# Fourier-domain causal mixing, two layer norms and a gated feed-forward block

A Trainium2 kernel in raw Bass, and a series of changes to it. Each change is traced through the code, then its result is given.

The kernel runs four batches of 512 rows, each as four 128-row tiles, through a Fourier-domain mixing layer and a gated feed-forward layer in twelve column blocks. TensorE multiplies and transposes into eight PSUM banks. ScalarE and VectorE move results out, mostly as a high and a low part, and GpSimd takes SBUF-only arithmetic such as weight rounding. While the feed-forward blocks of one batch run, the pieces of the next batch's mixing layer are placed between them. Each engine has a `Line`, a list of entries run in the order in which they were appended; an entry waits for the semaphore counts of earlier entries, and each named DMA stream has its own semaphore.

## The inputs

The reference program's inputs, by name, type and shape:

~~~text
L0_attn_x: float32 [4, 512, 512]
L0_attn_W_q: float32 [512, 512]
L0_attn_W_kv: float32 [512, 512]
L0_attn_W_o: float32 [512, 512]
L0_ffn_gate_w: float32 [512, 1536]
L0_ffn_up_w: float32 [512, 1536]
L0_ffn_down_w: float32 [1536, 512]
L0_ffn_gate_scale: float32 [1536]
L0_ffn_up_scale: float32 [1536]
L0_ffn_down_scale: float32 [512]
~~~

## The kernel

This version passes the check below.

~~~python
import numpy as np
import concourse.bass as bass
from concourse import mybir
from contextlib import ExitStack
F32 = mybir.dt.float32
F32R = mybir.dt.float32r
F16 = mybir.dt.float16
BF16 = mybir.dt.bfloat16
U16 = mybir.dt.uint16
ALU = mybir.AluOpType
ACT = mybir.ActivationFunctionType
AX = mybir.AxisListType
P = 128
NB = 4
NT = 4
KT = 4
D = 512
NI = 12
NH = 16
HD = 32
EPS = 1e-5
def constants():
    n = np.arange(HD)[:, None]
    j = np.arange(16)[None, :]
    ang = 2.0 * np.pi * n * j / HD
    alt = np.where(n[:, 0] % 2 == 0, 1.0, -1.0)
    fre, fim = np.sqrt(2.0) * np.cos(ang), -np.sqrt(2.0) * np.sin(ang)
    fre[:, 0], fim[:, 0] = 1.0, alt
    ire, iim = np.cos(ang) / HD, -np.sin(ang) / HD
    ire[:, 0], iim[:, 0] = 1.0 / HD, alt / HD
    fwd = np.zeros((P, 2, 64))
    inv = np.zeros((P, 2, 2, P))
    for h in range(4):
        r = slice(HD * h, HD * h + HD)
        fwd[r, 0, 16 * h:16 * h + 16] = fre
        fwd[r, 1, 16 * h:16 * h + 16] = fim
        for par in range(2):
            c = 16 * (4 * par + h)
            inv[r, par, 0, c:c + 16] = ire
            inv[r, par, 1, c:c + 16] = iim
    ident = np.eye(P)
    tri = np.triu(np.ones((P, P)))
    ones = np.ones((P, P))
    return (np.concatenate([fwd.reshape(P, -1), ident], 1).astype(np.float32),
            np.concatenate([inv.reshape(P, -1), tri, ones], 1).astype(np.float32))
class Line:
    def __init__(self, sem):
        self.sem, self.n, self.q = sem, 0, []
    def do(self, fn, *after, mark=True):
        self.q.append((fn, after, mark))
        if mark:
            self.n += 1
        return (self.sem, self.n)
    def run(self, eng):
        for fn, after, mark in self.q:
            for sem, value in after:
                eng.wait_ge(sem, value)
            ins = fn(eng)
            if mark:
                ins.then_inc(self.sem, 1)
def build(nc, x, xT, w_q, w_kv, woT, gate_w, up_w, down_w, gs_d, us_d, ds_d, cst_d, cst2_d, out):
    ctx = ExitStack()
    with ctx:
        def sb(name, shape, dt):
            return ctx.enter_context(nc.sbuf_tensor(name, shape, dt))
        def sem(name):
            return ctx.enter_context(nc.semaphore(name))
        cst = sb("cst", [P, 256], F32)
        gu = sb("gu", [P, 3, 8, 512], F16)
        dw = sb("dw", [P, NI, 512], F32R)
        wf = sb("wf", [P, 2, 2, KT, 512], F32R)
        wo = sb("wo", [P, 2, KT, 512], F32R)
        xTr = sb("xTr", [P, 2, 512], F32)
        xTs = sb("xTs", [P, 2, KT, 512], F32R)
        qk = sb("qk", [P, NT, 2, 512], F32)
        ks = sb("ks", [P, 2, NT, 512], F16)
        tu = sb("tu", [P, 2, 512], F32)
        pT = sb("pT", [P, 2, 512], F32R)
        h = sb("h", [P, 2, NT, 512], F32)
        hT = sb("hT", [P, 2, 2, KT, 512], F16)
        fu = sb("fu", [P, 2, 2, 512], F32R)
        sl = sb("sl", [P, 2, 512], F32)
        ff = sb("ff", [P, 2, 512], F32)
        ds = sb("ds", [P, 512], F32)
        gs = sb("gs", [P, NI], F32)
        us = sb("us", [P, NI], F32)
        tr16 = sb("tr16", [P, 2, P], F16)
        mq = sb("mq", [P, 3, 512], BF16)
        bst = sb("bst", [P, 8, 6], F32)
        mv1 = sb("mv1", [P, NT, 2], F32)
        mv2 = sb("mv2", [P, NT, 2], F32)
        S = sb("S", [P, NT, 32], F32)
        E, Q, y0, ya, yy = (sb(n, [P, NT, 33], F32) for n in ("E", "Q", "y0", "ya", "yy"))
        rv = sb("rv", [P, NT], F32)
        sc = sb("sc", [P, NT, 32], F32)
        E2 = sb("E2", [P, 5, NT], F32)
        wst = sb("wst", [P, 8, 6], F32)
        wmv = sb("wmv", [P, 8, 2], F32)
        fwd = cst[:, 0:128].rearrange("p (a c) -> p a c", a=2)
        ident = cst[:, 128:256]
        cst2 = sl[:, :, :].rearrange("p a n -> p (a n)")[:, 0:768]
        inv = cst2[:, 0:512].rearrange("p (a c) -> p a c", a=4)
        stage = hT[:, 1, :, :, :].rearrange("p a k n -> p (a k n)").bitcast(F32).rearrange("p (s n) -> p s n", s=4)
        raw = [hT[:, 0, :, :, :].rearrange("p a k n -> p (a k n)").bitcast(F32).rearrange("p (s n) -> p s n", s=4),
               gu[:, 1, :, :].rearrange("p k n -> p (k n)").bitcast(F32).rearrange("p (s n) -> p s n", s=4)]
        woR = gu[:, 2, :, :].rearrange("p k n -> p (k n)").bitcast(F32).rearrange("p (s n) -> p s n", s=4)
        def bank(name):
            return ctx.enter_context(nc.psum_tensor(name, [P, 512], F32))
        bd = [bank(f"bd{i}") for i in range(NT)]
        bg, bu = bank("bg"), bank("bu")
        ba = [bank("ba0"), bank("ba1")] + [bg, bu] + bd
        pe, act, dve, pool = (Line(sem(n)) for n in ("s_pe", "s_act", "s_dve", "s_pool"))
        sp = Line(sem("s_sp"))
        sent = {}
        def dma(dst, src, name, *after, on=None):
            if name not in sent:
                sent[name] = [sem("d_" + name), 0]
            s = sent[name]
            s[1] += 16
            (on or sp).do(lambda e: e.dma_start(dst, src).then_inc(s[0], 16), *after, mark=False)
            return (s[0], s[1])
        a_free = [[] for _ in ba]
        a_next, a_banks = [0], [8]
        def a_bank():
            i = a_next[0] % a_banks[0]
            a_next[0] += 1
            return i
        xtr_free = [[], []]
        xts_read = []
        t_xts = {}
        t_xtr = {}
        def load_xT(b, k):
            slot = k % 2
            src = xT[P * k:P * k + P, D * b:D * b + D]
            if b == 0:
                t_xtr[b, k] = dma(h[:, 1, k, :], src, f"x1{k}")
            else:
                t_xtr[b, k] = dma(xTr[:, slot, :], src, f"xtr{slot}", *xtr_free[slot])
        def split_xT(b, k, on=pool):
            src = h[:, 1, k, :] if b == 0 else xTr[:, k % 2, :]
            hi = act.do(lambda e: e.activation(xTs[:, 0, k, :], src, ACT.Copy), t_xtr[b, k], *xts_read)
            lo = on.do(lambda e: e.tensor_tensor(xTs[:, 1, k, :], src, xTs[:, 0, k, :].bitcast(F32), ALU.subtract), hi)
            if b == 0:
                h_free[1].append([hi, lo])
            else:
                xtr_free[k % 2] = [hi, lo]
            t_xts[b, k] = lo
        t_x = {}
        h_free = [[], []]
        t_mv1 = {}
        mv1_read = []
        def load_x(b):
            for t in range(NT):
                after = h_free[b % 2][t] if h_free[b % 2] else ()
                t_x[b, t] = dma(h[:, b % 2, t, :], x[D * b + P * t:D * b + P * t + P, :], f"x{b % 2}{t}", *after)
        def stats1(b, t):
            st = dve.do(lambda e: e.bn_stats(bst[:, t, :], h[:, b % 2, t, :]), t_x[b, t])
            t_mv1[b, t] = dve.do(lambda e: e.bn_aggr(mv1[:, t, :], bst[:, t, :]), st)
        qk_free = {}
        t_S = {}
        t_qk = {}
        sq_free = [[], []]
        t_sq = {}
        def round_one(b):
            if b == 0:
                rnd(pool)
                expo()
        def qk_piece(b, t):
            for w in range(2):
                qk_mm(b, t, w)
                qk_sum(b, t, w)
                if (t, w) != (NT - 1, 1):
                    round_one(b - 1)
        def qk_mm(b, t, w):
            i = a_bank()
            first = True
            for k in range(KT):
                for part_x, part_w in ((0, 0), (0, 1), (1, 0)):
                    after = a_free[i] if first else []
                    if part_x == part_w:
                        after = after + [t_xts[b, k], t_wf[w, k]]
                    last = k == KT - 1 and part_x == 1
                    pe_t = pe.do(lambda e, w=w, k=k, part_x=part_x, part_w=part_w, first=first, last=last, i=i: e.matmul(
                        ba[i][:, :], xTs[:, part_x, k, P * t:P * t + P], wf[:, w, part_w, k, :],
                        start=first, stop=last), *after, mark=last)
                    first = False
            t_sq[b, t, w] = act.do(lambda e, i=i, w=w: e.activation(tu[:, w, :], ba[i][:, :], ACT.Square), pe_t, *sq_free[w])
            cp = act.do(lambda e, i=i, w=w: e.activation(qk[:, t, w, :], ba[i][:, :], ACT.Copy),
                        *qk_free.get((t, w), []))
            a_free[i] = [cp]
            t_qk[b, t, w] = cp
            if t == NT - 1:
                xts_read[:] = [pe_t]
        def qk_sum(b, t, w):
            v = tu[:, w, :].rearrange("p (a c j) -> p c a j", a=2, c=NH)
            red = dve.do(lambda e: e.tensor_reduce(S[:, t, NH * w:NH * w + NH], v, AX.XY, ALU.add), t_sq[b, t, w])
            sq_free[w] = [red]
            t_S[b, t] = red
        def refined_rsqrt(e_ap, q_ap, y_ap, a_ap, out_ap, ready, meanwhile=lambda: None):
            sq = act.do(lambda e: e.activation(q_ap, e_ap, ACT.Sqrt), ready)
            meanwhile()
            r = dve.do(lambda e: e.reciprocal(y_ap, q_ap), sq)
            a = dve.do(lambda e: e.scalar_tensor_tensor(out=a_ap, in0=y_ap, scalar=-0.5, in1=y_ap,
                                                        op0=ALU.mult, op1=ALU.mult), r)
            b = dve.do(lambda e: e.tensor_tensor(a_ap, a_ap, e_ap, ALU.mult), a)
            return dve.do(lambda e: e.scalar_tensor_tensor(out=out_ap, in0=a_ap, scalar=1.5, in1=y_ap,
                                                           op0=ALU.add, op1=ALU.mult), b)
        t_sc = {}
        def norm_piece(b, ts, meanwhile=lambda: None):
            g = slice(ts[0], ts[-1] + 1)
            n = len(ts)
            ve = dve.do(lambda e: e.tensor_scalar(E[:, g, 0], mv1[:, g, 1], EPS, None, ALU.add), t_mv1[b, ts[-1]])
            r = dve.do(lambda e: e.reciprocal(rv[:, g], E[:, g, 0]), ve)
            ss = dve.do(lambda e: e.tensor_tensor(E[:, g, 1:33], S[:, g, :], rv[:, g].unsqueeze(2).broadcast_to([P, n, 32]),
                                                  ALU.mult), r, t_S[b, ts[-1]])
            y = refined_rsqrt(E[:, g, :], Q[:, g, :], y0[:, g, :], ya[:, g, :], yy[:, g, :], ss, meanwhile)
            m = dve.do(lambda e: e.tensor_tensor(sc[:, g, :], yy[:, g, 1:33], yy[:, g, 0:1].broadcast_to([P, n, 32]),
                                                 ALU.mult), y)
            for t in ts:
                t_sc[b, t] = m
        t_qn = {}
        t_ks = {}
        ks_free = {}
        def head_scale(t, w):
            return sc[:, t, NH * w:NH * w + NH].unsqueeze(1).unsqueeze(3).broadcast_to([P, 2, NH, 16])
        def split_heads(ap):
            return ap.rearrange("p (a c j) -> p a c j", a=2, c=NH)
        t_kn = {}
        t_carry = {}
        def scale_kv(b, t):
            kn = dve.do(lambda e: e.tensor_tensor(split_heads(qk[:, t, 1, :]), split_heads(qk[:, t, 1, :]),
                                                  head_scale(t, 1), ALU.mult), t_sc[b, t], t_qk[b, t, 1])
            t_kn[b, t] = kn
            if b == 0 or t == 0:
                split_kv(b, t)
        def split_kv(b, t):
            ready = t_kn[b, t]
            if (b, t) in t_carry:
                ready = pool.do(lambda e: e.tensor_tensor(qk[0:1, t, 1, :], qk[0:1, t, 1, :], qk[0:1, t - 1, 1, :], ALU.add),
                                ready, t_carry[b, t])
            hi = act.do(lambda e: e.activation(ks[:, 0, t, :], qk[:, t, 1, :], ACT.Copy), ready, *ks_free.get(t, []))
            t_ks[b, t] = pool.do(lambda e: e.tensor_tensor(ks[:, 1, t, :], qk[:, t, 1, :], ks[:, 0, t, :], ALU.subtract), hi)
        def scale_q(b, t, on=dve):
            t_qn[b, t] = on.do(lambda e: e.tensor_tensor(split_heads(qk[:, t, 0, :]), split_heads(qk[:, t, 0, :]),
                                                         head_scale(t, 0), ALU.mult), t_sc[b, t], t_qk[b, t, 0])
        t_p = {}
        tu_free = [[], []]
        t_c = {}
        t_read = {}
        def tri_piece(b, t):
            tri_mm(b, t)
            product(b, t)
        def tri_mm(b, t):
            i = a_bank()
            tiles = range(t + 1) if b == 0 else (t,)
            for s in tiles:
                for part in range(2):
                    first, last = s == tiles[0] and part == 0, s == t and part == 1
                    c = pe.do(lambda e, s=s, part=part, first=first, last=last: e.matmul(
                        ba[i][:, :], tr16[:, 0 if s == t else 1, :], ks[:, part, s, :], start=first, stop=last),
                        *(([*a_free[i]] + [t_ks[b, t], t_tr16]) if first else []), mark=last)
            if b > 0 or t == NT - 1:
                for s in tiles:
                    ks_free[s] = [c]
            t_c[b, t] = (i, c)
            t_read[b, t] = []
            if b > 0 and t < NT - 1:
                row = act.do(lambda e: e.activation(qk[96:128, t, 1, :], ba[i][96:128, :], ACT.Copy), c)
                t_read[b, t] = [row]
                t_carry[b, t + 1] = dma(qk[0:1, t, 1, :], qk[127:128, t, 1, :], "carry", row, on=act)
        def product(b, t):
            i, c = t_c[b, t]
            qn = qk[:, t, 0, :]
            own = b > 0 or t == 2
            buf = tu if own else ff
            T, U = buf[:, 0, :], buf[:, 1, :]
            tt = dve.do(lambda e: e.tensor_tensor(T, qn, ba[i][:, :], ALU.mult), c, t_qn[b, t], *t_read[b, t],
                        *tu_free[own], *(sq_free[0] + sq_free[1] if own else []))
            dve.do(lambda e: e.tensor_tensor(U[:, 0:256], qn[:, 0:256], ba[i][:, 256:512], ALU.mult))
            u = dve.do(lambda e: e.tensor_tensor(U[:, 256:512], qn[:, 256:512], ba[i][:, 0:256], ALU.mult))
            a_free[i] = [u]
            r = pool.do(lambda e: e.tensor_tensor(qn[:, 0:256], T[:, 0:256], T[:, 256:512], ALU.subtract), u)
            m = pool.do(lambda e: e.tensor_tensor(qn[:, 256:512], U[:, 0:256], U[:, 256:512], ALU.add))
            z = pool.do(lambda e: e.tensor_copy(split_heads(qn)[:, :, :, 0], split_heads(T)[:, :, :, 0]), r, m)
            tu_free[own] = [z]
            if own:
                sq_free[:] = [[z], [z]]
            t_p[b, t] = z
        pTs = [pT[:, :, :], fu[:, 0, :, :], fu[:, 1, :, :]]
        pT_free = [[], [], []]
        pT_next, pT_bufs = [0], [3]
        pT_at = {}
        t_pT = {}
        def pt_piece(b, t):
            i = a_bank()
            for j in range(KT):
                tp = pe.do(lambda e, j=j: e.transpose(ba[i][:, P * j:P * j + P], qk[:, t, 0, P * j:P * j + P], ident),
                           *([*a_free[i], t_p[b, t]] if j == 0 else []), mark=j == KT - 1)
            qk_free[t, 0] = [tp]
            n = pT_next[0] % pT_bufs[0]
            pT_next[0] += 1
            pT_at[b, t] = n
            dst = pTs[n]
            hi = act.do(lambda e: e.activation(dst[:, 0, :], ba[i][:, :], ACT.Copy), tp, *pT_free[n])
            lo = dve.do(lambda e: e.tensor_tensor(dst[:, 1, :], ba[i][:, :], dst[:, 0, :].bitcast(F32), ALU.subtract), hi)
            a_free[i] = [lo]
            t_pT[b, t] = lo
        t_h = {}
        t_mv2 = {}
        def o_piece(b, t):
            i = a_bank()
            first = True
            src = pTs[pT_at[b, t]]
            for j in range(KT):
                for part_p, part_w in ((0, 0), (0, 1), (1, 0)):
                    last = j == KT - 1 and part_p == 1
                    o = pe.do(lambda e, j=j, part_p=part_p, part_w=part_w, first=first, last=last: e.matmul(
                        ba[i][:, :], src[:, part_p, P * j:P * j + P], wo[:, part_w, j, :], start=first, stop=last),
                        *(([*a_free[i], t_pT[b, t]] + t_wo) if first else []), mark=last)
                    first = False
            pT_free[pT_at[b, t]] = [o]
            hh = h[:, b % 2, t, :]
            t_h[b, t] = dve.do(lambda e: e.tensor_tensor(hh, ba[i][:, :], hh, ALU.add), o, t_x[b, t])
            a_free[i] = [t_h[b, t]]
            st = dve.do(lambda e: e.bn_stats(bst[:, 4 + t, :], hh), t_h[b, t])
            t_mv2[b, t] = dve.do(lambda e: e.bn_aggr(mv2[:, t, :], bst[:, 4 + t, :]), st)
        t_r2 = {}
        def ln2_piece(b, ts, meanwhile=lambda: None):
            g = slice(ts[0], ts[-1] + 1)
            ve = dve.do(lambda e: e.tensor_scalar(E2[:, 0, g], mv2[:, g, 1], EPS, None, ALU.add), t_mv2[b, ts[-1]])
            r = refined_rsqrt(E2[:, 0, g], E2[:, 1, g], E2[:, 2, g], E2[:, 3, g], E2[:, 4, g], ve, meanwhile)
            for t in ts:
                t_r2[b, t] = r
        t_hT = {}
        hT_free = [[], []]
        t_hn = {}
        def hn_piece(b, t):
            hn = qk[:, t, 1, :]
            t_hn[b, t] = dve.do(lambda e: e.tensor_scalar(hn, h[:, b % 2, t, :], mv2[:, t, 0:1], E2[:, 4, t:t + 1],
                                                          ALU.subtract, ALU.mult), t_r2[b, t], t_ks[b, NT - 1])
        def ht_piece(b, t):
            i = a_bank()
            for k in range(KT):
                tp = pe.do(lambda e, k=k: e.transpose(ba[i][:, P * k:P * k + P], qk[:, t, 1, P * k:P * k + P], ident),
                           *([*a_free[i], t_hn[b, t]] if k == 0 else []), mark=k == KT - 1)
            qk_free[t, 1] = [tp]
            src = ba[i][:, :].rearrange("p (k n) -> p k n", k=KT)
            hi_ap = hT[:, b % 2, 0, :, P * t:P * t + P]
            lo_ap = hT[:, b % 2, 1, :, P * t:P * t + P]
            hi = act.do(lambda e: e.activation(hi_ap, src, ACT.Copy), tp, *hT_free[b % 2])
            lo = dve.do(lambda e: e.tensor_tensor(lo_ap, src, hi_ap, ALU.subtract), hi)
            a_free[i] = [lo]
            t_hT[b, t] = lo
        t_silu = {}
        t_f = {}
        ff_free = [[], []]
        ff_next = [0]
        pending = []
        g_free, u_free = [], []
        fu_free = [[], []]
        t_fu = {}
        def gu_piece(b, i):
            nonlocal g_free, u_free
            c, col = i // 4, P * (i % 4)
            n = b * NI + i
            for w, bk, free in ((0, bg, g_free), (1, bu, u_free)):
                for k in range(KT):
                    for part in range(2):
                        first, last = k == 0 and part == 0, k == KT - 1 and part == 1
                        m = pe.do(lambda e, w=w, bk=bk, k=k, part=part, first=first, last=last: e.matmul(
                            bk[:, :], gu[:, c, 4 * w + k, col:col + P], hT[:, b % 2, part, k, :], start=first, stop=last),
                            *((free + [t_hT[b, t] for t in range(NT)] + t_gu[c]) if first else []), mark=last)
                if w == 0:
                    tg = m
                else:
                    tu_ = m
            if i == NI - 1:
                hT_free[b % 2] = [tu_]
            s = sl[:, n % 2, :]
            r = ff_next[0] % 2
            ff_next[0] += 1
            f = ff[:, r, :]
            si = act.do(lambda e: e.activation(s, bg[:, :], ACT.Silu, scale=gs[:, i:i + 1]), tg, t_sc_load,
                        *([t_f[n - 2]] if n >= 2 else wo_raw_read))
            g_free = [si]
            t_f[n] = dve.do(lambda e: e.scalar_tensor_tensor(out=f, in0=bu[:, :], scalar=us[:, i:i + 1], in1=s,
                                                             op0=ALU.mult, op1=ALU.mult), tu_, si, *ff_free[r])
            u_free = [t_f[n]]
            pending.append((n, r, f))
        def fu_at(n):
            return (pT[:, :, :], pT_free[0]) if n == NB * NI - 1 else (fu[:, n % 2, :, :], fu_free[n % 2])
        def split_f():
            n, r, f = pending.pop()
            dst, free = fu_at(n)
            hi = act.do(lambda e: e.activation(dst[:, 0, :], f, ACT.Copy), t_f[n], *free)
            lo = dve.do(lambda e: e.tensor_tensor(dst[:, 1, :], f, dst[:, 0, :].bitcast(F32), ALU.subtract), hi)
            ff_free[r] = [hi, lo]
            t_fu[n] = lo
        d_free = [[] for _ in range(NT)]
        t_d = {}
        def d_piece(b, i):
            for t in range(NT):
                d_tile(b, i, t)
            fu_free[i % 2] = [t_d[NT - 1]]
        def d_tile(b, i, t):
            n = b * NI + i
            src = fu_at(n)[0]
            for part in range(2):
                t_d[t] = pe.do(lambda e, part=part: e.matmul(
                    bd[t][:, :], src[:, part, P * t:P * t + P], dw[:, i, :],
                    start=i == 0 and part == 0, stop=i == NI - 1 and part == 1),
                    *([t_fu[n]] + t_dw[i] + (d_free[t] if i == 0 else []) if part == 0 else []), mark=part == 1)
        t_y = {}
        def fin_scale(b, t):
            r = ff_next[0] % 2
            ff_next[0] += 1
            y = ff[:, r, :]
            m = dve.do(lambda e: e.tensor_tensor(y, bd[t][:, :], ds[:, :], ALU.mult), t_d[t], t_sc_load, *ff_free[r])
            d_free[t] = [m]
            t_y[b, t] = (r, y, m)
        def fin_add(b, t, on):
            r, y, m = t_y[b, t]
            hh = h[:, b % 2, t, :]
            a = on.do(lambda e: e.tensor_tensor(hh, y, hh, ALU.add), m)
            ff_free[r] = [a]
            h_free[b % 2][t:t + 1] = [[dma(out[D * b + P * t:D * b + P * t + P, :], hh, f"o{b % 2}{t}", a)]]
        def fin_piece(b):
            h_free[b % 2] = [[] for _ in range(NT)]
            for t in range(NT):
                fin_scale(b, t)
                fin_add(b, t, pool)
        chunks = []
        for c in range(3):
            for w, src in ((0, gate_w), (1, up_w)):
                for k in range(KT):
                    chunks.append((src[P * k:P * k + P, 512 * c:512 * c + 512], gu[:, c, 4 * w + k, :], c, None))
            for i in range(4 * c, 4 * c + 4):
                chunks.append((down_w[P * i:P * i + P, :], dw[:, i, :], c, i))
        t_gu = {c: [] for c in range(3)}
        t_dw = {}
        st_free = [[] for _ in range(4)]
        t_st = {}
        mq_free = [[], [], []]
        def load_chunk(n):
            t_st[n] = dma(stage[:, n % 4, :], chunks[n][0], f"st{n % 4}", *st_free[n % 4])
        MQ = 3
        e_next, r_next = [0], [0]
        t_e = {}
        def expo(count=1):
            for _ in range(count):
                n = e_next[0]
                if n == len(chunks):
                    return
                assert n < r_next[0] + MQ
                e_next[0] += 1
                m = mq[:, n % MQ, :]
                top = stage[:, n % 4, :].bitcast(U16).rearrange("p (n t) -> p n t", t=2)[:, :, 1]
                x = dve.do(lambda e, m=m, top=top: e.tensor_scalar(m.bitcast(U16), top, 0x7F80, 0x0040,
                                                                   ALU.bitwise_and, ALU.bitwise_or),
                           t_st[n], *mq_free[n % MQ])
                t_e[n] = dve.do(lambda e, m=m: e.tensor_scalar(m, m, 1.5 * 2.0 ** -6, 2.0 ** 20, ALU.max, ALU.mult), x)
        def rnd(*on):
            for eng in on:
                n = r_next[0]
                if n == len(chunks):
                    return
                r_next[0] += 1
                _, dst, c, i = chunks[n]
                w, m = stage[:, n % 4, :], mq[:, n % MQ, :]
                after = wo_raw_read if (i is None and c == 2) else raw_read[1] if (i is None and c == 1) else []
                a = eng.do(lambda e, w=w, m=m: e.tensor_tensor(w, w, m, ALU.add), t_e[n])
                b = eng.do(lambda e, w=w, m=m, dst=dst: e.tensor_tensor(dst, w, m, ALU.subtract), a, *after)
                mq_free[n % MQ] = [b]
                st_free[n % 4] = [b]
                if i is None:
                    t_gu[c].append(b)
                else:
                    t_dw[i] = [b]
                if n + 4 < len(chunks):
                    load_chunk(n + 4)
                else:
                    hT_free[1].append(b)
        t_raw = {}
        for w, src in ((0, w_q), (1, w_kv)):
            for f in range(KT):
                t_raw[w, f] = dma(raw[w][:, f, :], src[P * f:P * f + P, :], f"raw{w}{f}")
            if w == 0:
                t_cst = dma(cst[:, :], cst_d, "cst")
        for k in range(KT):
            load_xT(0, k)
        load_chunk(0)
        load_chunk(1)
        t_cst2 = dma(cst2, cst2_d, "cst2")
        load_x(0)
        load_chunk(2)
        load_chunk(3)
        t_woR = dma(woR, woT.rearrange("(f p) n -> p f n", p=P), "woR")
        load_xT(1, 0)
        load_xT(1, 1)
        dma(gs[:, :], gs_d, "sc")
        dma(us[:, :], us_d, "sc")
        t_sc_load = dma(ds[:, :], ds_d.rearrange("(a n) -> a n", a=1).broadcast_to([P, D]), "sc")
        t_wf = {}
        raw_read = [[], []]
        wo_raw_read = []
        def center():
            js = [(w, f, KT * w + f) for w in range(2) for f in range(KT)]
            st, ag, out = {}, {}, ([], [])
            for step in range(len(js) + 2):
                if step < len(js):
                    w, f, j = js[step]
                    st[j] = dve.do(lambda e, w=w, f=f, j=j: e.bn_stats(wst[:, j, :], raw[w][:, f, :]), t_raw[w, f])
                if 1 <= step <= len(js):
                    j = step - 1
                    ag[j] = dve.do(lambda e, j=j: e.bn_aggr(wmv[:, j, :], wst[:, j, :]), st[j])
                if 2 <= step:
                    w, f, j = js[step - 2]
                    if w == 0:
                        ng = dve.do(lambda e, j=j: e.tensor_scalar(wmv[:, j, 1:2], wmv[:, j, 0:1], -1.0, None, ALU.mult), ag[j])
                        out[w].append(act.do(lambda e, f=f, j=j: e.activation(raw[0][:, f, :], raw[0][:, f, :], ACT.Identity,
                                                                              bias=wmv[:, j, 1:2]), ng))
                    else:
                        out[w].append(dve.do(lambda e, f=f, j=j: e.tensor_scalar(raw[1][:, f, :], raw[1][:, f, :], wmv[:, j, 0:1],
                                                                                 None, ALU.subtract), ag[j]))
            return out
        def transform(w, t_c):
            at = [a_bank() for _ in range(KT)]
            done = {}
            for f in range(KT):
                for k, i in enumerate(at):
                    view = ba[i][:, :].rearrange("p (a n) -> p a n", a=2)
                    done[k] = pe.do(lambda e, f=f, view=view, k=k: e.matmul(
                        view[:, :, 64 * f:64 * f + 64], raw[w][:, f, P * k:P * k + P], fwd, start=True, stop=True),
                        *(a_free[i] + [t_cst] if f == 0 else []), *([t_c[f]] if k == 0 else []), mark=f == KT - 1)
            raw_read[w] = [done[KT - 1]]
            return at, done
        def split_wf(w, at, done):
            for k, i in enumerate(at):
                hi = act.do(lambda e, i=i, k=k: e.activation(wf[:, w, 0, k, :], ba[i][:, :], ACT.Copy), done[k])
                lo = dve.do(lambda e, i=i, k=k: e.tensor_tensor(wf[:, w, 1, k, :], ba[i][:, :],
                                                                wf[:, w, 0, k, :].bitcast(F32), ALU.subtract), hi)
                a_free[i] = [lo]
                t_wf[w, k] = lo
        t_wo = []
        def transform_o():
            for j in range(KT):
                part, half = j // 2, j % 2
                i = a_bank()
                for par in range(2):
                    m = pe.do(lambda e, i=i, par=par, part=part, half=half: e.matmul(
                        ba[i][:, :], inv[:, 2 * par + part, :], woR[:, 2 * half + par, :], start=par == 0, stop=par == 1),
                        *(a_free[i] + [t_woR, t_cst2] if par == 0 else []), mark=par == 1)
                hi = act.do(lambda e, i=i, j=j: e.activation(wo[:, 0, j, :], ba[i][:, :], ACT.Copy), m)
                lo = dve.do(lambda e, i=i, j=j: e.tensor_tensor(wo[:, 1, j, :], ba[i][:, :],
                                                                wo[:, 0, j, :].bitcast(F32), ALU.subtract), hi)
                a_free[i] = [lo]
                t_wo[:] = [lo]
                wo_raw_read[:] = [m]
        one = dve.do(lambda e: e.memset(Q[:, 0, 0:1], 1.0))
        act.do(lambda e: e.activation(Q[:, 0, 1:2], Q[:, 0, 0:1], ACT.Sqrt), one)
        t_c0, t_c1 = center()
        wf0 = transform(0, t_c0)
        split_xT(0, 0)
        split_xT(0, 1)
        split_xT(0, 2, dve)
        split_xT(0, 3, dve)
        split_wf(0, *wf0)
        wf1 = transform(1, t_c1)
        expo(2)
        split_wf(1, *wf1)
        hT_free[0] = raw_read[0]
        rnd(pool)
        expo()
        rnd(pool)
        qk_mm(0, 0, 0)
        qk_mm(0, 0, 1)
        qk_sum(0, 0, 0)
        qk_sum(0, 0, 1)
        t_tr16 = act.do(lambda e: e.activation(tr16[:, :, :], cst2[:, 512:768].rearrange("p (a n) -> p a n", a=2), ACT.Copy),
                        t_cst2)
        qk_mm(0, 1, 0)
        qk_mm(0, 1, 1)
        for t in range(NT):
            stats1(0, t)
        expo(2)
        rnd(pool, pool)
        qk_sum(0, 1, 0)
        qk_sum(0, 1, 1)
        norm_piece(0, [0, 1], lambda: expo(2))
        rnd(pool, pool)
        qk_mm(0, 2, 0)
        qk_mm(0, 2, 1)
        scale_kv(0, 0)
        scale_kv(0, 1)
        qk_sum(0, 2, 0)
        qk_sum(0, 2, 1)
        qk_mm(0, 3, 0)
        qk_mm(0, 3, 1)
        scale_q(0, 0)
        scale_q(0, 1)
        expo(1)
        qk_sum(0, 3, 0)
        qk_sum(0, 3, 1)
        split_xT(1, 0)
        split_xT(1, 1)
        load_xT(1, 2)
        load_xT(1, 3)
        tri_mm(0, 0)
        tri_mm(0, 1)
        norm_piece(0, [2, 3], lambda: product(0, 0))
        scale_kv(0, 2)
        scale_kv(0, 3)
        product(0, 1)
        scale_q(0, 2)
        scale_q(0, 3)
        load_x(1)
        transform_o()
        pt_piece(0, 0)
        tri_mm(0, 2)
        product(0, 2)
        pt_piece(0, 1)
        tri_mm(0, 3)
        product(0, 3)
        o_piece(0, 0)
        pt_piece(0, 2)
        o_piece(0, 1)
        pt_piece(0, 3)
        ln2_piece(0, [0, 1], lambda: expo(1))
        split_xT(1, 2)
        split_xT(1, 3)
        hn_piece(0, 0)
        hn_piece(0, 1)
        rnd(pool, pool)
        o_piece(0, 2)
        o_piece(0, 3)
        ln2_piece(0, [2, 3], lambda: expo(1))
        hn_piece(0, 2)
        hn_piece(0, 3)
        ht_piece(0, 0)
        ht_piece(0, 1)
        rnd(pool)
        qk_mm(1, 0, 0)
        ht_piece(0, 2)
        ht_piece(0, 3)
        qk_mm(1, 0, 1)
        expo()
        rnd(pool)
        qk_sum(1, 0, 0)
        expo()
        rnd(pool)
        qk_sum(1, 0, 1)
        expo()
        rnd(pool)
        expo()
        a_banks[0] = 2
        pT_bufs[0] = 1
        fu_free[:] = pT_free[1:]
        g_free, u_free = a_free[2], a_free[3]
        for t in range(NT):
            d_free[t] = a_free[4 + t]
            ff_free[t % 2] = tu_free[0]
        def before_d(b, slot):
            if slot in (0, 1) and (b, slot) != (1, 0):
                qk_piece(b, slot)
            if slot == 2:
                qk_piece(b, 3)
            if 6 <= slot <= 9:
                o_piece(b, slot - 6)
            if 5 <= slot <= 8:
                pt_piece(b, slot - 5)
            if slot == 3:
                scale_kv(b, 0)
                round_one(b - 1)
            if slot == 4:
                tri_piece(b, 0)
            if slot == 10:
                ht_piece(b, 0)
                ht_piece(b, 1)
            if slot == 11:
                ht_piece(b, 3)
        def behind_d(b, slot):
            if slot == 1:
                qk_piece(b, 2)
                for t in range(NT):
                    stats1(b, t)
                    if t == 1:
                        round_one(b - 1)
            if slot == 2:
                norm_piece(b, range(NT))
            if slot == 3:
                scale_kv(b, 1)
                scale_q(b, 0)
                scale_kv(b, 2)
                scale_kv(b, 3)
            if slot == 4:
                for t in range(1, NT):
                    scale_q(b, t)
            if 5 <= slot <= 7:
                tri_piece(b, slot - 4)
            if slot == 9:
                ln2_piece(b, range(NT))
                for t in range(NT):
                    hn_piece(b, t)
            if slot == 10:
                ht_piece(b, 2)
        for b in range(NB):
            for i in range(NI):
                gu_piece(b, i)
                if i < 3:
                    round_one(b)
                if b == 0 and i == 3:
                    rnd(pool)
                if b + 1 < NB and 5 <= i <= 7:
                    split_kv(b + 1, i - 4)
                if b == 0 and i >= 5:
                    rnd(pool)
                if b + 1 < NB:
                    before_d(b + 1, i)
                if (b, i) != (0, 0) and b * NI + i < NB * NI - 2:
                    d_piece(*divmod(b * NI + i - 1, NI))
                split_f()
                if i < 2:
                    round_one(b)
                if b + 1 < NB:
                    behind_d(b + 1, i)
                if i == 3:
                    round_one(b)
                if b == 0 and 3 < i < 9:
                    if i == 4:
                        expo()
                        rnd(dve)
                    rnd(dve)
                    expo(2)
                if i == 0 and b > 0:
                    fin_piece(b - 1)
                    if b + 1 < NB:
                        load_x(b + 1)
                if b + 2 < NB:
                    if i == 4:
                        load_xT(b + 2, 0)
                        load_xT(b + 2, 1)
                    if 6 <= i < 10:
                        split_xT(b + 2, i - 6)
                        if i < 8:
                            load_xT(b + 2, i - 4)
        b = NB - 1
        d_piece(b, NI - 3)
        for t, i in ((0, NI - 2), (1, NI - 2), (0, NI - 1), (2, NI - 2), (1, NI - 1), (3, NI - 2), (2, NI - 1), (3, NI - 1)):
            d_tile(b, i, t)
        h_free[b % 2] = [[] for _ in range(NT)]
        fin_scale(b, 0)
        fin_add(b, 0, pool)
        fin_scale(b, 1)
        fin_add(b, 1, pool)
        fin_scale(b, 2)
        fin_add(b, 2, dve)
        fin_scale(b, 3)
        fin_add(b, 3, dve)
        for name, s in sent.items():
            if name[0] == "o":
                sp.do(lambda e: e.nop(), (s[0], s[1]), mark=False)
        with nc.Block() as block:
            @block.sync
            def _(e):
                sp.run(e)
            @block.tensor
            def _(e):
                pe.run(e)
            @block.scalar
            def _(e):
                act.run(e)
            @block.vector
            def _(e):
                dve.run(e)
            @block.gpsimd
            def _(e):
                pool.run(e)
def kernel(L0_attn_x, L0_attn_W_q, L0_attn_W_kv, L0_attn_W_o, L0_ffn_gate_w, L0_ffn_up_w, L0_ffn_down_w,
           L0_ffn_gate_scale, L0_ffn_up_scale, L0_ffn_down_scale):
    import concourse.bacc as bacc
    from concourse.bass_utils import run_bass_kernel_spmd
    x = np.ascontiguousarray(np.asarray(L0_attn_x).reshape(NB * D, D))
    cst, cst2 = constants()
    arrays = {
        "x": x,
        "xT": np.ascontiguousarray(x.T),
        "w_q": np.ascontiguousarray(L0_attn_W_q),
        "w_kv": np.ascontiguousarray(L0_attn_W_kv),
        "woT": np.ascontiguousarray(np.asarray(L0_attn_W_o).T),
        "gate_w": np.ascontiguousarray(L0_ffn_gate_w),
        "up_w": np.ascontiguousarray(L0_ffn_up_w),
        "down_w": np.ascontiguousarray(L0_ffn_down_w),
        "gs": np.ascontiguousarray(np.asarray(L0_ffn_gate_scale).reshape(NI, P).T),
        "us": np.ascontiguousarray(np.asarray(L0_ffn_up_scale).reshape(NI, P).T),
        "ds": np.ascontiguousarray(L0_ffn_down_scale),
        "cst": cst,
        "cst2": cst2,
    }
    nc = bacc.Bacc("TRN2", target_bir_lowering=False, num_devices=1)
    args = [nc.dram_tensor(n + "_dram", a.shape, mybir.dt.from_np(a.dtype), kind="ExternalInput").ap()
            for n, a in arrays.items()]
    out = nc.dram_tensor("out_dram", (NB * D, D), F32, kind="ExternalOutput").ap()
    build(nc, *args, out)
    r = run_bass_kernel_spmd(nc, [{n + "_dram": a for n, a in arrays.items()}], core_ids=[0])
    return r.results[0]["out_dram"].reshape(NB, D, D)
~~~

## The check

Each version is built for the chip and then run in the instruction-level simulator with its race detector on. The run must end, and the outputs must be finite and agree with the reference within bounds. A version can fail by a data race (a PSUM bank conflict among them), a semaphore race, a deadlock, NaN or inf, wrong values, a read of memory that it has not written, or a refusal by the build. The simulator fills memory that was never written with NaN and refuses most reads of bytes that still belong to an earlier tile.

## Change 1, to the kernel above

~~~diff
--- before.py
+++ after.py
@@ -29,15 +29,13 @@
     ire, iim = np.cos(ang) / HD, -np.sin(ang) / HD
     ire[:, 0], iim[:, 0] = 1.0 / HD, alt / HD
     fwd = np.zeros((P, 2, 64))
-    inv = np.zeros((P, 2, 2, P))
+    inv = np.zeros((P, 2, 64))
     for h in range(4):
         r = slice(HD * h, HD * h + HD)
         fwd[r, 0, 16 * h:16 * h + 16] = fre
         fwd[r, 1, 16 * h:16 * h + 16] = fim
-        for par in range(2):
-            c = 16 * (4 * par + h)
-            inv[r, par, 0, c:c + 16] = ire
-            inv[r, par, 1, c:c + 16] = iim
+        inv[r, 0, 16 * h:16 * h + 16] = ire
+        inv[r, 1, 16 * h:16 * h + 16] = iim
     ident = np.eye(P)
     tri = np.triu(np.ones((P, P)))
     ones = np.ones((P, P))
@@ -98,8 +96,8 @@
         wmv = sb("wmv", [P, 8, 2], F32)
         fwd = cst[:, 0:128].rearrange("p (a c) -> p a c", a=2)
         ident = cst[:, 128:256]
-        cst2 = sl[:, :, :].rearrange("p a n -> p (a n)")[:, 0:768]
-        inv = cst2[:, 0:512].rearrange("p (a c) -> p a c", a=4)
+        cst2 = sl[:, :, :].rearrange("p a n -> p (a n)")[:, 0:384]
+        inv = cst2[:, 0:128]
         stage = hT[:, 1, :, :, :].rearrange("p a k n -> p (a k n)").bitcast(F32).rearrange("p (s n) -> p s n", s=4)
         raw = [hT[:, 0, :, :, :].rearrange("p a k n -> p (a k n)").bitcast(F32).rearrange("p (s n) -> p s n", s=4),
                gu[:, 1, :, :].rearrange("p k n -> p (k n)").bitcast(F32).rearrange("p (s n) -> p s n", s=4)]
@@ -291,10 +289,12 @@
         pT_next, pT_bufs = [0], [3]
         pT_at = {}
         t_pT = {}
+        def four_heads(ap, j):
+            return ap.rearrange("p (a j c) -> p j a c", a=2, j=KT)[:, j, :, :]
         def pt_piece(b, t):
             i = a_bank()
             for j in range(KT):
-                tp = pe.do(lambda e, j=j: e.transpose(ba[i][:, P * j:P * j + P], qk[:, t, 0, P * j:P * j + P], ident),
+                tp = pe.do(lambda e, j=j: e.transpose(ba[i][:, P * j:P * j + P], four_heads(qk[:, t, 0, :], j), ident),
                            *([*a_free[i], t_p[b, t]] if j == 0 else []), mark=j == KT - 1)
             qk_free[t, 0] = [tp]
             n = pT_next[0] % pT_bufs[0]
@@ -544,18 +544,16 @@
         t_wo = []
         def transform_o():
             for j in range(KT):
-                part, half = j // 2, j % 2
                 i = a_bank()
-                for par in range(2):
-                    m = pe.do(lambda e, i=i, par=par, part=part, half=half: e.matmul(
-                        ba[i][:, :], inv[:, 2 * par + part, :], woR[:, 2 * half + par, :], start=par == 0, stop=par == 1),
-                        *(a_free[i] + [t_woR, t_cst2] if par == 0 else []), mark=par == 1)
+                m = pe.do(lambda e, i=i, j=j: e.matmul(ba[i][:, :], inv, woR[:, j, :], start=True, stop=True),
+                          *a_free[i], t_woR, t_cst2)
                 hi = act.do(lambda e, i=i, j=j: e.activation(wo[:, 0, j, :], ba[i][:, :], ACT.Copy), m)
-                lo = dve.do(lambda e, i=i, j=j: e.tensor_tensor(wo[:, 1, j, :], ba[i][:, :],
-                                                                wo[:, 0, j, :].bitcast(F32), ALU.subtract), hi)
-                a_free[i] = [lo]
+                cp = act.do(lambda e, i=i, j=j: e.activation(woR[:, j, :], ba[i][:, :], ACT.Copy))
+                lo = pool.do(lambda e, j=j: e.tensor_tensor(wo[:, 1, j, :], woR[:, j, :], wo[:, 0, j, :].bitcast(F32), ALU.subtract),
+                             cp)
+                a_free[i] = [cp]
                 t_wo[:] = [lo]
-                wo_raw_read[:] = [m]
+                wo_raw_read[:] = [lo]
         one = dve.do(lambda e: e.memset(Q[:, 0, 0:1], 1.0))
         act.do(lambda e: e.activation(Q[:, 0, 1:2], Q[:, 0, 0:1], ACT.Sqrt), one)
         t_c0, t_c1 = center()
@@ -576,7 +574,7 @@
         qk_mm(0, 0, 1)
         qk_sum(0, 0, 0)
         qk_sum(0, 0, 1)
-        t_tr16 = act.do(lambda e: e.activation(tr16[:, :, :], cst2[:, 512:768].rearrange("p (a n) -> p a n", a=2), ACT.Copy),
+        t_tr16 = act.do(lambda e: e.activation(tr16[:, :, :], cst2[:, 128:384].rearrange("p (a n) -> p a n", a=2), ACT.Copy),
                         t_cst2)
         qk_mm(0, 1, 0)
         qk_mm(0, 1, 1)
~~~

The change shrinks the inverse constants to one 128-column block, does each `transform_o` step in one matmul with its low part on GpSimd via `woR`, and transposes `four_heads` slices in `pt_piece`. Two things are to be checked: whether the column order from `four_heads` matches the rows of `wo` made from `inv` and `woR[:, j, :]`, and whether `wo_raw_read` covers every use of `woR` and `cst2` before reuse.

`four_heads` views 512 columns as `(a j c)` with a = 2, j = 4, c = 64. Slice `j` takes columns 64j to 64j+63, then the same range plus 256: the real, then the imaginary slots of heads 4j to 4j+3. `inv` holds `ire` in columns 0 to 63 and `iim` in 64 to 127, and `woR[:, j, :]` holds the same four heads. The row orders agree.

`cp` follows `hi` on ScalarE, `hi` waits for `m`, and `lo` waits for `cp`. The last `lo` therefore stands behind every matmul on `cst2` and every access to `woR`. Chunks 24 to 31 and the first two `Silu` writes into `sl` wait for it.

The Trainium skill's page "TensorE: Matmul & The Clock Gate" gives a transpose as `in.T @ identity`, so its input is the stationary operand. That operand may have one free dimension beside the partitions. The slice of `qk[:, t, 0, :]` has two: 2 at step 256 and 64 at step 1. They merge only if the outer step is 64, so the transpose in `pt_piece` cannot be built.

Verdict: the build refuses it.

Result: the version was refused by the build.

~~~text
AssertionError: matmul: the stationary operand (lhsT) lowers to [[4096, 128], [256, 2], [1, 64]], which must be a [K, M] pattern with exactly one free dimension (got 3 dims including the partition dim); slice or rearrange lhsT so its free dims merge (the compiler back end: "RHS AP can only have one free dimension")
  line 764, in build: @block.tensor
  line 766, in _: pe.run(e)
  line 56, in run: ins = fn(eng)
  line 297, in <lambda>: tp = pe.do(lambda e, j=j: e.transpose(ba[i][:, P * j:P * j + P], four_heads(qk[:, t, 0, :], j), ident),
~~~

## Change 2, to the kernel above

~~~diff
--- before.py
+++ after.py
@@ -259,22 +259,17 @@
                     c = pe.do(lambda e, s=s, part=part, first=first, last=last: e.matmul(
                         ba[i][:, :], tr16[:, 0 if s == t else 1, :], ks[:, part, s, :], start=first, stop=last),
                         *(([*a_free[i]] + [t_ks[b, t], t_tr16]) if first else []), mark=last)
-            if b > 0 or t == NT - 1:
-                for s in tiles:
+            if t == NT - 1:
+                for s in range(NT):
                     ks_free[s] = [c]
             t_c[b, t] = (i, c)
-            t_read[b, t] = []
-            if b > 0 and t < NT - 1:
-                row = act.do(lambda e: e.activation(qk[96:128, t, 1, :], ba[i][96:128, :], ACT.Copy), c)
-                t_read[b, t] = [row]
-                t_carry[b, t + 1] = dma(qk[0:1, t, 1, :], qk[127:128, t, 1, :], "carry", row, on=act)
         def product(b, t):
             i, c = t_c[b, t]
             qn = qk[:, t, 0, :]
             own = b > 0 or t == 2
             buf = tu if own else ff
             T, U = buf[:, 0, :], buf[:, 1, :]
-            tt = dve.do(lambda e: e.tensor_tensor(T, qn, ba[i][:, :], ALU.mult), c, t_qn[b, t], *t_read[b, t],
+            tt = dve.do(lambda e: e.tensor_tensor(T, qn, ba[i][:, :], ALU.mult), c, t_qn[b, t],
                         *tu_free[own], *(sq_free[0] + sq_free[1] if own else []))
             dve.do(lambda e: e.tensor_tensor(U[:, 0:256], qn[:, 0:256], ba[i][:, 256:512], ALU.mult))
             u = dve.do(lambda e: e.tensor_tensor(U[:, 256:512], qn[:, 256:512], ba[i][:, 0:256], ALU.mult))
~~~

The change removes the activation copy and carry DMA from `tri_mm`, drops `t_read` from the waits in `product`, and sets `ks_free` for all tiles only at the last tile. Two things are to be checked: whether for `b > 0` the sum for tile `t` still includes all earlier tiles, and whether the `ks_free` ticket covers every matmul that reads a `ks` tile before its rewrite.

For `b > 0`, `tiles` is `(t,)`, so `tri_mm` multiplies only `ks[:, part, t, :]` by the triangle `tr16[:, 0, :]`. Earlier tiles entered by one path: `row` copied the bank's last partitions into `qk`, the DMA moved partition 127 to partition 0, and `split_kv` added that row to row 0 of the next tile under `if (b, t) in t_carry`. No line fills `t_carry` now, so the test is false for every tile and the sum starts again at each one. In batches 1 to 3, tile 3 (rows 384 to 511) sums 1 to 128 keys where 385 to 512 belong; tiles 1 and 2 lose their prefixes too. Batch 0 keeps `range(t + 1)`.

`c` of tile 3 is the last matmul of its batch to read `ks`. The Trainium skill's page "TensorE: Matmul & The Clock Gate" has matmuls complete in program order, so this ticket covers all four tiles before the next batch's `hi`. With `row` gone, `product` needs no `t_read`. The run is ordered, but `product` multiplies by truncated sums.

Verdict: it gives wrong values.

Result: the version gave wrong values.

~~~text
output 0 (4, 512, 512): relative error 6.600e-02 (under 2e-2 is asked for); farthest at (3, 471, 152): -0.15830707550048828 for 0.33501213788986206
~~~

## Change 3, to the kernel above

~~~diff
--- before.py
+++ after.py
@@ -29,15 +29,13 @@
     ire, iim = np.cos(ang) / HD, -np.sin(ang) / HD
     ire[:, 0], iim[:, 0] = 1.0 / HD, alt / HD
     fwd = np.zeros((P, 2, 64))
-    inv = np.zeros((P, 2, 2, P))
+    inv = np.zeros((P, 2, 64))
     for h in range(4):
         r = slice(HD * h, HD * h + HD)
         fwd[r, 0, 16 * h:16 * h + 16] = fre
         fwd[r, 1, 16 * h:16 * h + 16] = fim
-        for par in range(2):
-            c = 16 * (4 * par + h)
-            inv[r, par, 0, c:c + 16] = ire
-            inv[r, par, 1, c:c + 16] = iim
+        inv[r, 0, 16 * h:16 * h + 16] = ire
+        inv[r, 1, 16 * h:16 * h + 16] = iim
     ident = np.eye(P)
     tri = np.triu(np.ones((P, P)))
     ones = np.ones((P, P))
@@ -98,8 +96,8 @@
         wmv = sb("wmv", [P, 8, 2], F32)
         fwd = cst[:, 0:128].rearrange("p (a c) -> p a c", a=2)
         ident = cst[:, 128:256]
-        cst2 = sl[:, :, :].rearrange("p a n -> p (a n)")[:, 0:768]
-        inv = cst2[:, 0:512].rearrange("p (a c) -> p a c", a=4)
+        cst2 = sl[:, :, :].rearrange("p a n -> p (a n)")[:, 0:384]
+        inv = cst2[:, 0:128]
         stage = hT[:, 1, :, :, :].rearrange("p a k n -> p (a k n)").bitcast(F32).rearrange("p (s n) -> p s n", s=4)
         raw = [hT[:, 0, :, :, :].rearrange("p a k n -> p (a k n)").bitcast(F32).rearrange("p (s n) -> p s n", s=4),
                gu[:, 1, :, :].rearrange("p k n -> p (k n)").bitcast(F32).rearrange("p (s n) -> p s n", s=4)]
@@ -268,6 +266,8 @@
                 row = act.do(lambda e: e.activation(qk[96:128, t, 1, :], ba[i][96:128, :], ACT.Copy), c)
                 t_read[b, t] = [row]
                 t_carry[b, t + 1] = dma(qk[0:1, t, 1, :], qk[127:128, t, 1, :], "carry", row, on=act)
+        def slot_0(ap):
+            return ap.rearrange("p (c j) -> p c j", j=16)[:, :, 0]
         def product(b, t):
             i, c = t_c[b, t]
             qn = qk[:, t, 0, :]
@@ -291,10 +291,12 @@
         pT_next, pT_bufs = [0], [3]
         pT_at = {}
         t_pT = {}
+        def four_heads(ap, j):
+            return ap.rearrange("p (a j c) -> p j a c", a=2, j=KT)[:, j, :, :]
         def pt_piece(b, t):
             i = a_bank()
             for j in range(KT):
-                tp = pe.do(lambda e, j=j: e.transpose(ba[i][:, P * j:P * j + P], qk[:, t, 0, P * j:P * j + P], ident),
+                tp = pe.do(lambda e, j=j: e.transpose(ba[i][:, P * j:P * j + P], four_heads(qk[:, t, 0, :], j), ident),
                            *([*a_free[i], t_p[b, t]] if j == 0 else []), mark=j == KT - 1)
             qk_free[t, 0] = [tp]
             n = pT_next[0] % pT_bufs[0]
@@ -544,18 +546,16 @@
         t_wo = []
         def transform_o():
             for j in range(KT):
-                part, half = j // 2, j % 2
                 i = a_bank()
-                for par in range(2):
-                    m = pe.do(lambda e, i=i, par=par, part=part, half=half: e.matmul(
-                        ba[i][:, :], inv[:, 2 * par + part, :], woR[:, 2 * half + par, :], start=par == 0, stop=par == 1),
-                        *(a_free[i] + [t_woR, t_cst2] if par == 0 else []), mark=par == 1)
+                m = pe.do(lambda e, i=i, j=j: e.matmul(ba[i][:, :], inv, woR[:, j, :], start=True, stop=True),
+                          *a_free[i], t_woR, t_cst2)
                 hi = act.do(lambda e, i=i, j=j: e.activation(wo[:, 0, j, :], ba[i][:, :], ACT.Copy), m)
-                lo = dve.do(lambda e, i=i, j=j: e.tensor_tensor(wo[:, 1, j, :], ba[i][:, :],
-                                                                wo[:, 0, j, :].bitcast(F32), ALU.subtract), hi)
-                a_free[i] = [lo]
+                cp = act.do(lambda e, i=i, j=j: e.activation(woR[:, j, :], ba[i][:, :], ACT.Copy))
+                lo = pool.do(lambda e, j=j: e.tensor_tensor(wo[:, 1, j, :], woR[:, j, :], wo[:, 0, j, :].bitcast(F32), ALU.subtract),
+                             cp)
+                a_free[i] = [cp]
                 t_wo[:] = [lo]
-                wo_raw_read[:] = [m]
+                wo_raw_read[:] = [lo]
         one = dve.do(lambda e: e.memset(Q[:, 0, 0:1], 1.0))
         act.do(lambda e: e.activation(Q[:, 0, 1:2], Q[:, 0, 0:1], ACT.Sqrt), one)
         t_c0, t_c1 = center()
@@ -576,7 +576,7 @@
         qk_mm(0, 0, 1)
         qk_sum(0, 0, 0)
         qk_sum(0, 0, 1)
-        t_tr16 = act.do(lambda e: e.activation(tr16[:, :, :], cst2[:, 512:768].rearrange("p (a n) -> p a n", a=2), ACT.Copy),
+        t_tr16 = act.do(lambda e: e.activation(tr16[:, :, :], cst2[:, 128:384].rearrange("p (a n) -> p a n", a=2), ACT.Copy),
                         t_cst2)
         qk_mm(0, 1, 0)
         qk_mm(0, 1, 1)
~~~

The change reduces the inverse constants to 128 columns, gives `pt_piece` strided `four_heads` inputs, rebuilds `transform_o` around one matmul and a GpSimd subtract, and adds an uncalled helper, `slot_0`. Two things are to be checked: whether `four_heads` orders the rows of `pT` as `inv` orders those of `wo`, and whether `cp` overwrites `woR[:, j, :]` only after its matmul and frees the bank only after `hi`.

`inv` now has columns 16h to 16h+15 for the real part of head h and 64 + 16h onward for the imaginary part. With `woR[:, j, :]`, row 64a + 16h + s of `wo[:, :, j, :]` belongs to part a, head 4j + h. `four_heads` picks column 256a + 64j + 16h + s of the product for that same row, so the orders agree.

`hi` waits for `m`, the only matmul on `woR[:, j, :]`, and `cp` comes behind `hi` in ScalarE's FIFO. The overwrite follows the read, and `a_free[i] = [cp]` frees the bank after both copies. `slot_0` is never called.

What remains is the form of the operand. `e.transpose` multiplies its transposed input by `ident`, which makes the input stationary, and a stationary operand must have a single free dimension. Here a runs over 2 with step 256 and c over 64 with step 1. Since 64 columns at step 1 end 192 short of the next block, the two cannot fold into one run of 128. The build stops at the transpose in `pt_piece`.

Verdict: the build refuses it.

Result: the version was refused by the build.

~~~text
AssertionError: matmul: the stationary operand (lhsT) lowers to [[4096, 128], [256, 2], [1, 64]], which must be a [K, M] pattern with exactly one free dimension (got 3 dims including the partition dim); slice or rearrange lhsT so its free dims merge (the compiler back end: "RHS AP can only have one free dimension")
  line 766, in build: @block.tensor
  line 768, in _: pe.run(e)
  line 56, in run: ins = fn(eng)
  line 299, in <lambda>: tp = pe.do(lambda e, j=j: e.transpose(ba[i][:, P * j:P * j + P], four_heads(qk[:, t, 0, :], j), ident),
~~~

## Change 4, to the kernel above

~~~diff
--- before.py
+++ after.py
@@ -29,15 +29,13 @@
     ire, iim = np.cos(ang) / HD, -np.sin(ang) / HD
     ire[:, 0], iim[:, 0] = 1.0 / HD, alt / HD
     fwd = np.zeros((P, 2, 64))
-    inv = np.zeros((P, 2, 2, P))
+    inv = np.zeros((P, 2, 64))
     for h in range(4):
         r = slice(HD * h, HD * h + HD)
         fwd[r, 0, 16 * h:16 * h + 16] = fre
         fwd[r, 1, 16 * h:16 * h + 16] = fim
-        for par in range(2):
-            c = 16 * (4 * par + h)
-            inv[r, par, 0, c:c + 16] = ire
-            inv[r, par, 1, c:c + 16] = iim
+        inv[r, 0, 16 * h:16 * h + 16] = ire
+        inv[r, 1, 16 * h:16 * h + 16] = iim
     ident = np.eye(P)
     tri = np.triu(np.ones((P, P)))
     ones = np.ones((P, P))
@@ -98,8 +96,8 @@
         wmv = sb("wmv", [P, 8, 2], F32)
         fwd = cst[:, 0:128].rearrange("p (a c) -> p a c", a=2)
         ident = cst[:, 128:256]
-        cst2 = sl[:, :, :].rearrange("p a n -> p (a n)")[:, 0:768]
-        inv = cst2[:, 0:512].rearrange("p (a c) -> p a c", a=4)
+        cst2 = sl[:, :, :].rearrange("p a n -> p (a n)")[:, 0:384]
+        inv = cst2[:, 0:128]
         stage = hT[:, 1, :, :, :].rearrange("p a k n -> p (a k n)").bitcast(F32).rearrange("p (s n) -> p s n", s=4)
         raw = [hT[:, 0, :, :, :].rearrange("p a k n -> p (a k n)").bitcast(F32).rearrange("p (s n) -> p s n", s=4),
                gu[:, 1, :, :].rearrange("p k n -> p (k n)").bitcast(F32).rearrange("p (s n) -> p s n", s=4)]
@@ -291,6 +289,8 @@
         pT_next, pT_bufs = [0], [3]
         pT_at = {}
         t_pT = {}
+        def four_heads(ap, j):
+            return ap.rearrange("p (a j c) -> p j a c", a=2, j=KT)[:, j, :, :]
         def pt_piece(b, t):
             i = a_bank()
             for j in range(KT):
@@ -528,9 +528,8 @@
             done = {}
             for f in range(KT):
                 for k, i in enumerate(at):
-                    view = ba[i][:, :].rearrange("p (a n) -> p a n", a=2)
-                    done[k] = pe.do(lambda e, f=f, view=view, k=k: e.matmul(
-                        view[:, :, 64 * f:64 * f + 64], raw[w][:, f, P * k:P * k + P], fwd, start=True, stop=True),
+                    done[k] = pe.do(lambda e, f=f, i=i, k=k: e.matmul(
+                        ba[i][:, P * f:P * f + P], raw[w][:, f, P * k:P * k + P], fwd, start=True, stop=True),
                         *(a_free[i] + [t_cst] if f == 0 else []), *([t_c[f]] if k == 0 else []), mark=f == KT - 1)
             raw_read[w] = [done[KT - 1]]
             return at, done
@@ -544,18 +543,16 @@
         t_wo = []
         def transform_o():
             for j in range(KT):
-                part, half = j // 2, j % 2
                 i = a_bank()
-                for par in range(2):
-                    m = pe.do(lambda e, i=i, par=par, part=part, half=half: e.matmul(
-                        ba[i][:, :], inv[:, 2 * par + part, :], woR[:, 2 * half + par, :], start=par == 0, stop=par == 1),
-                        *(a_free[i] + [t_woR, t_cst2] if par == 0 else []), mark=par == 1)
+                m = pe.do(lambda e, i=i, j=j: e.matmul(ba[i][:, :], inv, woR[:, j, :], start=True, stop=True),
+                          *a_free[i], t_woR, t_cst2)
                 hi = act.do(lambda e, i=i, j=j: e.activation(wo[:, 0, j, :], ba[i][:, :], ACT.Copy), m)
-                lo = dve.do(lambda e, i=i, j=j: e.tensor_tensor(wo[:, 1, j, :], ba[i][:, :],
-                                                                wo[:, 0, j, :].bitcast(F32), ALU.subtract), hi)
-                a_free[i] = [lo]
+                cp = act.do(lambda e, i=i, j=j: e.activation(woR[:, j, :], ba[i][:, :], ACT.Copy))
+                lo = pool.do(lambda e, j=j: e.tensor_tensor(wo[:, 1, j, :], woR[:, j, :], wo[:, 0, j, :].bitcast(F32), ALU.subtract),
+                             cp)
+                a_free[i] = [cp]
                 t_wo[:] = [lo]
-                wo_raw_read[:] = [m]
+                wo_raw_read[:] = [lo]
         one = dve.do(lambda e: e.memset(Q[:, 0, 0:1], 1.0))
         act.do(lambda e: e.activation(Q[:, 0, 1:2], Q[:, 0, 0:1], ACT.Sqrt), one)
         t_c0, t_c1 = center()
@@ -576,7 +573,7 @@
         qk_mm(0, 0, 1)
         qk_sum(0, 0, 0)
         qk_sum(0, 0, 1)
-        t_tr16 = act.do(lambda e: e.activation(tr16[:, :, :], cst2[:, 512:768].rearrange("p (a n) -> p a n", a=2), ACT.Copy),
+        t_tr16 = act.do(lambda e: e.activation(tr16[:, :, :], cst2[:, 128:384].rearrange("p (a n) -> p a n", a=2), ACT.Copy),
                         t_cst2)
         qk_mm(0, 1, 0)
         qk_mm(0, 1, 1)
~~~

The change has `transform` write each group's 128 columns contiguously, shrinks `inv` to 128 columns, uses one matmul per `transform_o` step with a GpSimd subtract, and defines `four_heads` without calling it. Two things are to be checked: whether the column order of `wf` is the one that `split_heads` and `product` assume for `qk` and `ks`, and whether `wo_raw_read` and `a_free` cover the new accesses to `woR` and the banks.

`transform` now writes `ba[i][:, P * f:P * f + P]`, and `fwd` has its real block of 64 columns before its imaginary block. Column 128f + 64a + 16h + s of `wf`, and so of `qk` and `ks`, holds part a of head 4f + h. `split_heads`, `qk_sum` and `product` still read column 256a + 16c + s as part a of head c. Head 0's imaginary part lies at 64 to 79, which they take for the real part of head 4; column 256, taken for head 0's imaginary part, is the real part of head 8.

`qk_sum` therefore adds squares of heads 0 and 8, and `head_scale` applies that norm. `product` subtracts `T[:, 256:512]` from `T[:, 0:256]`, mixing the two heads. `pt_piece` and the new `wo` rows agree with the new columns, but they receive these mixed products, so the output is wrong.

For the second place, `cp` follows `hi`, which waits for `m`, and `lo` waits for `cp`. `wo_raw_read` and `a_free` cover `woR`, `cst2` and the bank. Nothing races; the fault is in the values alone.

Verdict: it gives wrong values.

Result: the version gave wrong values.

~~~text
output 0 (4, 512, 512): relative error 1.113e-01 (under 2e-2 is asked for); farthest at (3, 387, 305): 0.11977637559175491 for 0.8079726099967957
~~~
